# A change to a kernel

A Trainium2 kernel in raw Bass for eight cores. Each change is traced through the code before it is run; then its result is given, and at the end why.

## The inputs

From the reference program:

~~~python
kernel_name = 'mk_vit_tower_d1_tok_img256_r4_ca8fe8'
~~~

The reference program's inputs, by name, type and shape, before any split over the cores:

~~~text
x: float32 [16, 1, 224, 224]
L0_tok_W: float32 [64, 64]
L0_tok_b: float32 [64]
L0_attn_Wk: float32 [64, 64]
L0_attn_Wq: float32 [64, 64]
L0_attn_Wv: float32 [64, 64]
L0_attn_Wlr: float32 [64, 1]
L0_attn_blr: float32 [1]
L0_attn_Ws: float32 [2, 64, 64]
L0_attn_bs: float32 [2, 64]
L0_ffn_ln1_w: float32 [64]
L0_ffn_ln2_w: float32 [64]
L0_ffn_wq: float32 [64, 64]
L0_ffn_wk: float32 [32, 64]
L0_ffn_wv: float32 [32, 64]
L0_ffn_wo: float32 [64, 64]
L0_ffn_router_w: float32 [8, 64]
L0_ffn_w1: float32 [8, 170, 64]
L0_ffn_w2: float32 [8, 64, 170]
L0_ffn_w3: float32 [8, 170, 64]
~~~

## The kernel

This version passes the check below. Parts that the changes do not touch are left out, as marked.

~~~python
from contextlib import ExitStack
import numpy as np
import concourse.bass as bass
from concourse import mybir
F32 = mybir.dt.float32
F32R = mybir.dt.float32r
BF16 = mybir.dt.bfloat16
ALU = mybir.AluOpType
ACT = mybir.ActivationFunctionType
AX = mybir.AxisListType
IMAGES = 16
CORES = 8
OWN = IMAGES // CORES
SIDE = 28
TOK = SIDE * SIDE
TP = 112
NT = TOK // TP
D = 64
PATCH = 8
NH, NKV, HD = 4, 2, 16
# ... lines 21 to 26 left out
PAIR_W = 2 * MAIN + TAIL_W
CHUNKS = [(0, 4), (4, 7)]
HALF = IMAGES * TOK // 2
WIDE = 512
GROUP_W = [WIDE] * (HALF // WIDE) + [HALF % WIDE]
GROUPS = len(GROUP_W)
GROUP_AT = [sum(GROUP_W[:g]) for g in range(GROUPS)]
CHUNK = 128
BANK = 512
def key_chunks(qt):
    keys, n = (qt + 1) * TP, -(-(qt + 1) * TP // BANK)
    return [(k * keys // n, (k + 1) * keys // n) for k in range(n)]
FILLS = sum(len(key_chunks(qt)) for qt in range(NT)) * NH
# ... lines 40 to 54 stand in the diff
C_FOLD = C_DEN + 128
C_LOW64 = C_FOLD + 64
C_LOW32 = C_LOW64 + 1
C_MAXROW = C_LOW32 + 1
C_RANK = C_MAXROW + NH
C_ALL = C_RANK + NT * NE
F_TOK, F_KV, F_W1, F_W1T, F_KT, F_COLS = 0, D, 3 * D, 4 * D, 5 * D, 7 * D
F_BTOK, F_B0, F_B1, F_BLR, F_WLR = range(F_COLS, F_COLS + 5)
F_ALL = F_COLS + 5
# ... lines 64 to 70 stand in the diff
            src = (out * 2 + r // 64) * HD + d
            low = part % 2 if out < 2 else part // 2
            c[src, (C_SELL if low else C_SELH) + out * 128 + r] = 1
    for p in range(PAIRS):
        for r in range(128):
            e = 2 * p + r // 64
            c[e, C_PAIR + p * 128 + r] = 1
            c[32 + e, C_PAIR + p * 128 + r] = 1
    for r in range(128):
        c[32 * (r // 32) + HD, C_DEN + r] = 1
    c[:, C_FOLD:C_FOLD + 64] = np.concatenate([np.eye(64), np.eye(64)])
# ... lines 82 to 85 left out
    c[:, C_RANK:C_RANK + NT * NE] = np.tile(np.arange(NE, 0, -1), NT)
# ... lines 87 to 92 left out
    inv = 1.0 / 10000.0 ** (np.arange(0, HD, 2, dtype=np.float32) / HD)
    freqs = np.outer(np.arange(TOK, dtype=np.float32), inv)
    emb = np.concatenate([freqs, freqs], -1)
    sign = np.where(np.arange(HD) < HD // 2, -1, 1).astype(np.float32)
    cos = np.tile(np.cos(emb).T, (NH + NKV, 1))
    sin = np.tile((np.sin(emb) * sign).T, (NH + NKV, 1))
    return c, np.stack([cos, sin], 1).astype(np.float32)
# ... lines 100 to 106 left out
        ins.then_inc(self.sem, 1)
        self.eng.wait_ge(self.sem, self.base + self.n)
def vit_block(nc, A):
    ctx = ExitStack()
    with ctx:
        def sb(name, shape, dt=F32):
            return ctx.enter_context(nc.sbuf_tensor(name, shape, dt))
        def sem(name):
            return ctx.enter_context(nc.semaphore(name))
        con = sb("con", [128, C_ALL])
# ... lines 117 to 124 stand in the diff
        nws = sb("nws", [128, 2, D + 1])
        wq_pair = sb("wq_pair", [128, 128])
        centre = sb("centre", [128, D])
        ln_bias = sb("ln_bias", [128, 2])
        NV = NKV * HD
        NA = 2 * QK
        NB = NE
        araw = sb("araw", [128, NA + NV])
        attnw = sb("attnw", [128, NA + NV])
        rraw = sb("rraw", [128, NB])
# ... lines 135 to 153 left out
        rows = [TP, NT, D]
        st = each("st", [TP, 8, NT])
        st2 = sb("st2", [TP, 8, NT])
        kx = each("kx", [Q_ROWS, NKV, TOK], F32R)
# ... lines 158 to 166 left out
        wide = lambda name: first(name, [128, WIDE])
# ... lines 168 to 176 left out
        hsq, logv, rs1 = [[wide(f"{n}_{k}") for k in range(2)] for n in ("hsq", "logv", "rs1")]
        error, dz2f, dsum, dz1f = [wide(n) for n in ("error", "dz2f", "dsum", "dz1f")]
        si2, t2, si2m, u2 = [wide(n) for n in ("si2", "t2", "si2m", "u2")]
        alr_rows = first("alr_rows", [128, 2 * HALF // CHUNK])
        si1, u1 = [[wide(f"{n}_{k}") for k in range(2)] for n in ("si1", "u1")]
        t1, si1m = wide("t1"), wide("si1m")
# ... lines 183 to 185 left out
        own_mid = [first(f"own_mid{i}", rows) for i in range(OWN)]
        own_sq = [first(f"own_sq{i}", rows) for i in range(OWN)]
        first_room.close()
        h2, x2 = each("h2", rows), each("x2", rows)
        qx = each("qx", [Q_ROWS, NH, TOK], F32R)
        pv = each("pv", [128, TOK])
        yn = sb("yn", [128, TOK])
        sq2 = sb("sq2", rows)
# ... lines 194 to 214 left out
        zz = sb("zz", [128, 2, 448])
        zacc = sb("zacc", [128, TOK])
        P = ctx.enter_context(nc.psum_tensor("P", [128, 8, BANK], F32))
        B_DZ, B_Z1, B_KMV, B_Z2, B_DA, B_XS = 0, 2, 3, 4, 5, 6
        GRAD_AT = BANK // 2
        flat = P[:, :, :].rearrange("p b n -> p (b n)")
# ... lines 221 to 227 left out
        def in_turn(order, **stages):
            for name in order:
                next(stages[name], None)
            for stage in stages.values():
# ... lines 232 to 235 left out
        def second_pass(recall, memory, prepare, residual, maxima, shift, scores, after, route, spread, experts, finish):
            in_turn(ATTENTION_TURN, o=recall(), m=memory(), p=prepare(0), q=prepare(1), d=residual(), x=maxima(0), u=shift(0),
# ... lines 238 to 240 left out
        signals = {
            "loaded": "each of FIRST_LOADS has landed",
            "own_in": "the patch weights and this core's own patches have landed",
            **{f"patch_in{k}": f"sync: part {k} of all images' patches has landed" for k in range(PATCH_LOADS)},
            "later_loaded": "each of LATER_LOADS has landed",
            "pool_set": "Pool: one memset done (Pool's own order)",
            "first_set": "Pool: the memsets that the first stage reads are done",
            "set_done": "Pool: the remaining memsets are done",
            "dve_steps": "DVE: one step of a chain of dependent DVE instructions done",
            "bias_ps": "PE: mean of the patch bias",
            "fold_w_ps": "PE: both layers' weights folded with the key projection",
# ... lines 252 to 258 stand in the diff
            "hsq_ready": "ACT: their squares",
            "var_ps": "PE: variance of each token, on every feature's row",
            "log_ready": "ACT: ln(variance + eps)",
            "rs1_ready": "ACT: 1 / standard deviation",
            "x1f_ready": "DVE: normalised tokens, over the group's patches",
            "own_ps": "PE: own image's tokens, token-major",
            "own_saved": "ACT: the same in SBUF",
            "own_var": "DVE: their variance",
            "own_rstd": "Pool: their 1 / standard deviation",
            "own_ready": "DVE: own image's normalised tokens",
# ... lines 269 to 271 left out
            "early_ps": "PE: the tokens' part of layer 2's pre-activation (odd counts), of the error (even counts)",
            "kmv_ps": "PE: keys - values + silu of layer 1",
# ... lines 274 to 280 left out
            "dsum_ready": "DVE: the same with the skip path's part",
            "slope1": "DVE: layer 1's slope",
            "grad_added": "DVE: group g's part of the weight gradients, added in SBUF",
            "dz1_ready": "DVE: layer 1's gradient, feature-major",
            "xs_turned": "PE: tokens (odd counts), silu of layer 1 (even counts) turned to rows",
            "xs_saved": "ACT: those rows in SBUF",
            "alr_ready": "ACT: tanh of the learning-rate logits",
            "dz_turned": "PE: a layer's gradient turned to rows",
            "dz_saved": "DVE: those rows times the learning rate",
# ... lines 290 to 292 left out
            "nws_ready": "DVE: updated weights and biases",
# ... lines 294 to 299 left out
            "attnw_ready": "ACT: the attention's weights times its norm's",
# ... lines 301 to 314 left out
            "h2_saved": "DVE: an image's part of it in SBUF",
            "rest_ps": "PE: a chunk of the normalised tokens, token-major",
            "rest_saved": "ACT: an image's part of it in SBUF",
            "qx_zero": "Pool: rows below the queries zeroed",
            "smax_ps": "PE: one block of masked scores",
            "smax_read": "DVE: its row maximum",
            "max_ready": "DVE: all row maxima of an image",
            "mxt_ps": "PE: a chunk's maxima as rows",
            "mrow_act": "ACT: one head's maxima row, chunk 0",
            "mrow_dve": "DVE: one head's maxima row, chunk 1",
            "st_ps": "PE: two heads' shifted scores, keys on partitions",
            "exp_done": "ACT: their exponentials",
            "diag_done": "Pool: future keys of a diagonal block zeroed",
            "pv_ps": "PE: a piece's weighted values and sums",
            "pv_saved": "ACT: a chunk of them in SBUF",
            "den_ps": "PE: each head's sum on all its rows",
# ... lines 331 to 342 left out
            "xmh_ready": "ACT: its high part",
# ... lines 344 to 347 left out
            "wt_ready": "DVE: the experts' weights by token",
            "wt_ps": "PE: the same turned to rows",
            "wth_ready": "ACT: their high part",
# ... lines 351 to 355 left out
            "bw_ps": "PE: a pair's routing weights on its rows",
            "bw_saved": "ACT: the same in SBUF",
            "y_ps": "PE: w2 products of a pair",
            "z_ready": "DVE: w2 products times routing weights",
            "z_added": "Pool: pairs summed so far (4 a chunk)",
            "fold_ps": "PE: both experts of each pair summed, token rows",
# ... lines 362 to 364 left out
        S = {name: sem(name) for name in signals}
        in_prepare = {
            "qk_ps": "PE: queries and keys of a chunk, then values",
            "rope_read": "DVE: a chunk's two products with cos and sin",
            "rope_done": "DVE: their sum",
            "qkh_ready": "ACT: its high part",
            "qkl_ready": "DVE: its low part",
            "v_saved": "ACT: the values in SBUF",
            "spread0_ps": "PE: chunk 0 of two heads' rows",
            "spread1_ps": "PE: chunk 1 of two heads' rows",
            "rows0_ready": "chunk 0 of those rows in SBUF",
# ... lines 376 to 383 stand in the diff
            return 4 * i + (0 if c else 2)
        def spread_bank(i, o):
            return 4 * i + (2 if o == 1 else 0)
        OWN_FROM = 4
        OWN_BANK = [4 + (OWN_FROM + 2 + i) % 4 for i in range(OWN)]
        SHIFT_BANK = 6
        SPREAD_BANK = [4, 0]
        XT_BANK = B_DZ
        H_BANK = [B_Z2, B_KMV]
        QUERY_BANK = [B_Z1, 1]
# ... lines 394 to 397 left out
        def spread_rows(eng, copy, i, o, c):
            dst, first, b = kx[i] if o == 2 else qx[i], 0 if o == 2 else 2 * o, spread_bank(i, o) + c
            eng.wait_ge(SP[i][f"spread{c}_ps"], o + 1)
            copy(dst[0:64, first, tok_cols(c)], P[0:64, b, 0:width(c)])
            copy(dst[0:64, first + 1, tok_cols(c)],
                 P[64:128, b, 0:width(c)]).then_inc(SP[i][f"rows{c}_ready"], 1)
# ... lines 404 to 406 left out
        for k in range(2 * PAIRS):
            part = slice(k * PAIR_W, (k + 1) * PAIR_W)
            SPLIT.append((mraw[:, part], wmh[:, part], wml[:, part], 1))
        FIRST_LOADS = ((fraw[:], A["fw"]), (con[:, 0:C_FIRST], A["con"][:, 0:C_FIRST]), (ws[:], A["ws"]))
        LATER_LOADS = ((con[:, C_FIRST:], A["con"][:, C_FIRST:]), (rope[:], A["rope"]), (wq_pair[:], A["wq"]),
# ... lines 412 to 433 left out
        def _(pool):
# ... lines 435 to 438 left out
            for i in range(OWN):
                settings += [(v1[i][:], 0.0), (mx[i][:], 0.0), (kx[i][64:, :, :].bitcast(F32), 1.0),
# ... lines 441 to 448 left out
            half = con[0:TP, C_HALF:C_HALF + NT]
# ... lines 450 to 457 left out
            def recall():
                pool.wait_ge(S["nws_ready"], 1)
                for k in range(OWN):
                    nc.gpsimd.memset(qx[k][64:, :, :].bitcast(F32), 0.0).then_inc(S["qx_zero"], 1)
# ... lines 462 to 466 left out
            def residual():
                pool.wait_ge(S["qx_zero"], OWN)
                pool.wait_ge(SP[1]["qkl_ready"], 2)
# ... lines 470 to 472 left out
                    pool.wait_ge(S["xrs_ready"], 2 + c + 1)
                    if c:
                        pool.wait_ge(S["xln_ready"], c)
                    nc.gpsimd.tensor_tensor(xln[:, cols], xc[:, cols], rs_ln[:, cols], ALU.mult).then_inc(S["xln_ready"], 1)
                pool.wait_ge(S["xln_ready"], 2)
                yield
            def maxima(i):
                yield
            def shift(i):
# ... lines 482 to 487 stand in the diff
                        for hp in range(2):
                            pool.wait_ge(S["exp_done"], i * 22 + 2 * n + hp + 1)
                            d = pt[0:TP, (11 * i + n) % 2, 2 * hp:2 * hp + 2, kb * TP:(kb + 1) * TP]
                            nc.gpsimd.affine_select(out=d, in_=d, compare_op=ALU.is_ge, fill=0.0, base=0,
                                                    pattern=[[0, 2], [1, TP]], channel_multiplier=-1
                                                    ).then_inc(S["diag_done"], 1)
                    yield
            def after(i):
                for k in range(2):
# ... lines 497 to 505 left out
            def experts(j):
                for n in range(27):
                    if n % 3 == 2 and n > 2:
# ... lines 509 to 518 left out
                        before = zz[:, 0, 0:w] if p == 1 else zacc[:, cols]
                        ins = nc.gpsimd.tensor_tensor(zacc[:, cols], before, zz[:, g % 2, 0:w], ALU.add)
# ... lines 521 to 525 left out
        def _(pe):
            mm = nc.tensor.matmul
            def transposes(src, rows, b, ready):
                for c, (t0, t1) in enumerate(CHUNKS):
                    for t in range(t0, t1):
                        last = nc.tensor.transpose(P[0:rows, b + c, (t - t0) * TP:(t - t0 + 1) * TP],
# ... lines 532 to 535 left out
            mm(P[:, 4, 0:1], con[:, C_MEAN:C_MEAN + 128], fraw[:, F_BTOK:F_BTOK + 1],
               start=True, stop=True).then_inc(S["bias_ps"], 1)
            for l in range(2):
                last = mm(P[:, 5, l * D:(l + 1) * D], fraw[0:D, F_KT:F_KT + 2 * D], ws[0:D, l, 0:D], start=True, stop=True)
            last.then_inc(S["fold_w_ps"], 1)
            mm(P[0:D, 6, 0:D], con[0:D, C_LESS0:C_LESS0 + D], fraw[0:D, F_KV:F_KV + D],
               start=True, stop=True).then_inc(S["less0_ps"], 1)
            def tiled(b, lhs, rhs, ready):
                for t in range(NT):
                    last = mm(P[0:TP, b, t * D:(t + 1) * D], lhs(t), rhs, start=True, stop=True)
# ... lines 546 to 551 left out
            def same_half(bank, weights, moving, g, first, last):
                for r in halves:
                    ins = mm(P[r, bank, 0:GROUP_W[g]], weights(r), moving[r, :], start=first, stop=last)
                return ins
            def other_half(bank, weights, moving, g, first, last):
                for k, r in enumerate(halves):
                    ins = mm(P[halves[1 - k], bank, 0:GROUP_W[g]], weights[r, :], moving[r, :], start=first, stop=last)
# ... lines 559 to 566 left out
            def variances(g):
# ... lines 568 to 572 left out
                same_half(4 + g % 4, lambda r: con[r, C_MEAN + r.start:C_MEAN + r.stop], hsq[g % 2][:, 0:GROUP_W[g]], g, True,
# ... lines 574 to 584 left out
            def to_rows(src, g, banks, at, weights, turned_back):
                for j in range(GROUP_W[g] // CHUNK):
                    for k, r in enumerate(halves):
                        for c in halves:
                            tok = slice(j * CHUNK + c.start, j * CHUNK + c.stop)
                            last = mm(P[c, banks[k], at + j * D:at + (j + 1) * D], src[r, tok], weights(r),
                                      start=True, stop=True)
                last.then_inc(S[turned_back], 1)
            def gradient(g):
# ... lines 594 to 596 left out
                for t in range(n):
                    for c in halves:
                        for k, r in enumerate(halves):
                            last = mm(P[c, B_DZ + 1 - k, GRAD_AT:GRAD_AT + 2 * D], xs_rows[g % 2][r, t, c],
# ... lines 601 to 664 left out
            mm(P[:, B_DA, 0:D], wk_less0[0:D, :], gsum[0:D, 0:D], start=True, stop=True)
            mm(P[:, B_DA + 1, 0:D], wk_less0[:], gsum[:, D:2 * D], start=True, stop=True)
            for l in range(2):
                for half in range(2):
                    last = mm(P[half * D:(half + 1) * D, BIAS_BANK, l:l + 1], gsum[0:1, l * D:(l + 1) * D], ident[0:1, 0:1],
# ... lines 670 to 672 left out
            def by_image(bank, weights, moving, c, first=True, last=True):
                for r in halves:
                    ins = mm(P[r, bank, 0:width(c)], weights(r), moving[r, tok_cols(c)], start=first, stop=last)
# ... lines 676 to 689 left out
            def memory():
# ... lines 691 to 693 left out
                for c, (t0, t1) in enumerate(CHUNKS):
# ... lines 695 to 699 left out
                    by_image(VAR_BANK + c, lambda r: con[r, C_MEAN + r.start:C_MEAN + r.stop], xsq, c).then_inc(S["xvar_ps"], 1)
                yield
                pe.wait_ge(S["attnw_ready"], 1)
                for c in range(2):
# ... lines 704 to 709 left out
                    for k in range(2):
                        for i, r in enumerate(halves):
                            last = mm(P[0:QK, qk_bank(i, c) + k, 0:width(c)], attnw[r, k * QK:(k + 1) * QK],
                                      xa[r, tok_cols(c)], start=True, stop=True)
                            if k:
                                last.then_inc(SP[i]["qk_ps"], 1)
# ... lines 716 to 718 left out
            def prepare(i):
                b = 4 * i
                S = SP[i]
# ... lines 722 to 726 left out
                for t in range(NT):
                    last = mm(P[0:TP, b + 2, t * NV:(t + 1) * NV], xa[halves[i], t * TP:(t + 1) * TP], attnw[halves[i], NA:NA + NV],
# ... lines 729 to 734 left out
                for o in range(3):
                    for c in range(2):
# ... lines 737 to 741 left out
                        if o == 2:
                            pe.wait_ge(S[f"rows{c}_ready"], 1)
                        bank = spread_bank(i, o) + c
                        mm(P[:, bank, 0:width(c)], sel[0:QK, o, :], qkh[i][:, tok_cols(c)], start=True, stop=False)
                        mm(P[:, bank, 0:width(c)], sel[0:QK, 3 + o, :], qkl[i][:, tok_cols(c)], start=False,
                           stop=True).then_inc(S[f"spread{c}_ps"], 1)
                    yield
            def residual():
                for c, (t0, t1) in enumerate(CHUNKS):
                    pe.wait_ge(SP[1][f"rows{c}_ready"], 2)
                    pe.wait_ge(S["xln_ready"], c + 1)
                    for t in range(t0, t1):
                        last = nc.tensor.transpose(P[0:TP, REST_BANK + c, (t - t0) * 128:(t - t0 + 1) * 128],
                                                   xln[:, t * TP:(t + 1) * TP], ident)
                    last.then_inc(S["rest_ps"], 1)
# ... lines 757 to 785 stand in the diff
            def shift(i):
                for c, (t0, t1) in enumerate(CHUNKS):
                    if c == 0:
                        pe.wait_ge(S["smax_read"], FILLS * i + EARLY_FILLS)
                    else:
                        pe.wait_ge(S["max_ready"], i + 1)
                    if i:
                        pe.wait_ge(S["pv_saved"], c + 1)
                    else:
                        pe.wait_ge(S["rest_saved"], 2 * OWN)
                    for t in range(t0, t1):
                        last = mm(P[64:96, SHIFT_BANK + c, (t - t0) * TP:(t - t0 + 1) * TP], mx[i][:, t, :],
                                  ident[0:TP, 0:TP], start=True, stop=True)
# ... lines 799 to 819 stand in the diff
                    if q0 == kb * TP:
                        pe.wait_ge(S["diag_done"], 14 * i + 2 * kb + 2)
                    c = n >= EARLY_PIECES
                    for h in range(NH):
# ... lines 824 to 837 stand in the diff
                    pe.wait_ge(S["smax_read"], FILLS * OWN)
                pe.wait_ge(S["pv_saved"], 2 * i + 2)
                for c in range(2):
                    mm(P[:, DEN_BANK[i] + c, 0:width(c)], con[:, C_DEN:C_DEN + 128], pv[i][:, tok_cols(c)], start=True,
                       stop=True).then_inc(S["den_ps"], 1)
                yield
                pe.wait_ge(S["yn_ready"], 2 * i + 2)
                if i:
                    pe.wait_ge(S["wts_ready"], 2)
                tiled(b, lambda t: yn[:, t * TP:(t + 1) * TP], wo[:], S["wo_ps"])
                yield
            def route(i):
# ... lines 850 to 854 left out
                for t in range(NT):
                    last = mm(P[0:TP, b, t * 2 * NE:(t + 1) * 2 * NE], xm[i][:, t * TP:(t + 1) * TP], wr[:],
# ... lines 857 to 863 left out
            def experts(j):
                def up(n):
                    c, p, k = n // 12, n // 3 % 4, n % 3
                    m = TAIL_W if k == 2 else MAIN
                    for b, ready, freed in ((2, "h1_ps", "silu_done"), (4, "h3_ps", "hh_ready")):
                        if n >= 2:
                            pe.wait_ge(S[freed], 24 * j + n - 1)
                        elif n == 0 and b == 2 and not j:
                            pe.wait_ge(S["exp_done"], 22 * OWN)
                        if n == 0 and b == 2:
                            pe.wait_ge(S["xm_ready"], 2 * j + 2)
                        elif n == 0 and b == 4:
# ... lines 876 to 881 left out
                        for w in (wmh, wml):
                            last = mm(P[0:m, b + n % 2, 0:width(c)], w[:, o:o + m], xm[j][:, tok_cols(c)],
                                      start=(w is wmh), stop=(w is wml))
                        last.then_inc(S[ready], 1)
                def down(g):
# ... lines 887 to 893 left out
                    mm(P[:, 7, 0:w], selp[:, p, :], wts[j][:, tok_cols(c)], start=True,
# ... lines 895 to 898 left out
                    elif not j:
                        pe.wait_ge(S["den_log"], 2 * OWN)
                    for e in range(2):
                        mm(P[64 * e:64 * e + 64, 6, 0:w], w2[:, 3 * p + e, :], hh[:, g % 2, e, 0:w], start=True,
                           stop=False)
                    for e in range(2):
                        last = mm(P[64 * e:64 * e + 64, 6, 0:w], w2[64 * e:64 * e + TAIL, 3 * p + 2, :],
# ... lines 906 to 913 left out
            def finish(j):
                for c, (t0, t1) in enumerate(CHUNKS):
# ... lines 916 to 921 left out
                    for t in range(t0, t1):
                        last = mm(fold_out(end, c, t - t0), zacc[:, t * TP:(t + 1) * TP],
                                  con[:, C_FOLD:C_FOLD + 64], start=True, stop=not end)
                    if end:
                        pe.wait_ge(S["z_ready"], 8 * OWN)
                        for t in range(t1 - t0):
                            last = mm(fold_out(end, c, t), zz[:, 1, t * TP:(t + 1) * TP],
                                      con[:, C_FOLD:C_FOLD + 64], start=False, stop=True)
# ... lines 930 to 933 left out
        def _(act):
            copy = lambda out, in_: nc.scalar.activation(out, in_, ACT.Copy)
            def evacuate(dst, rows, b, ps, ready, i, per, n, S=S):
                for c in range(2):
                    act.wait_ge(S[ps], i * per + n + c)
                    copy(dst[0:rows, tok_cols(c)], P[0:rows, b + c, 0:width(c)]).then_inc(S[ready], 1)
# ... lines 940 to 947 left out
            def rows_saved(dst, first, at, w, n, skip=0):
                act.wait_ge(S["xs_turned"], n)
                m = w // CHUNK
                rows = dst[:, 0:2 * m, first + skip:first + D].rearrange("p (h j) f -> p h j f", h=2)
                copy(rows, row_tiles(at, w)[:, :, :, skip:]).then_inc(S["xs_saved"], 1)
# ... lines 953 to 1046 left out
            def prepare(i):
                if i:
                    yield
                for c in range(2):
                    act.wait_ge(SP[i]["rope_done"], c + 1)
                    copy(qkh[i][:, tok_cols(c)], qk[i][:, tok_cols(c)]).then_inc(SP[i]["qkh_ready"], 1)
# ... lines 1053 to 1056 left out
                act.wait_ge(SP[i]["qk_ps"], 3)
                copy(v1[i][:, :, :, 0:HD], P[0:TP, 4 * i + 2, 0:NT * NV].rearrange("p (t g d) -> p t g d", g=NKV, d=HD)
                     ).then_inc(SP[i]["v_saved"], 1)
# ... lines 1060 to 1073 left out
            def shift(i):
                act.wait_ge(S["mxt_ps"], 2 * i + 1)
                for h in range(NH):
                    nc.scalar.activation(qx[i][64:96, h, tok_cols(0)], P[64:96, SHIFT_BANK, 0:width(0)], ACT.Copy,
                                         scale=con[64:96, C_MAXROW + h:C_MAXROW + h + 1]
                                         ).then_inc(S["mrow_act"], 1)
                yield
                yield
            def scores(i):
                def saved(c, pieces):
                    act.wait_ge(S["pv_ps"], 11 * i + pieces)
# ... lines 1085 to 1092 stand in the diff
                        m = 22 * i + 2 * n + hp
                        act.wait_ge(S["st_ps"], m + 1)
                        b = (m % 2) * 2
# ... lines 1096 to 1104 stand in the diff
                    cols = tok_cols(c)
                    act.wait_ge(S["den_ps"], 2 * i + c + 1)
                    nc.scalar.activation(yn[:, cols], P[:, DEN_BANK[i] + c, 0:width(c)], ACT.Ln).then_inc(S["den_log"], 1)
                    act.wait_ge(S["den_log"], 2 * i + c + 1)
                    nc.scalar.activation(yn[:, cols], yn[:, cols], ACT.Exp, scale=-1.0).then_inc(S["rden_ready"], 1)
                yield
            def route(i):
                if i:
                    act.wait_ge(S["wts_ready"], 2 * i)
                evacuate(xmh, 128, AFTER_BANK[i], "xd2_ps", "xmh_ready", i, 2, 1)
# ... lines 1115 to 1143 left out
        def _(dve):
# ... lines 1145 to 1149 left out
            def variance(src, centre, var, link, st, sq, xc=None):
                if centre:
                    link(V.reduce_sum(st[:, 0, :], src, axis=AX.X))
                    link(V.scalar_tensor_tensor(xc, over_tiles(st[:, 0, :]), -1.0 / D, src, ALU.mult, ALU.add))
                    src = xc
                link(V.tensor_tensor(sq, src, src, ALU.mult))
                link(V.reduce_sum(st[:, 5, :], sq, axis=AX.X))
                V.tensor_scalar(st[:, 2, :], st[:, 5, :], 1.0 / D, EPS_LN if centre else EPS_RMS, ALU.mult,
                                ALU.add).then_inc(var, 1)
            dve.wait_ge(S["loaded"], 16 * len(FIRST_LOADS))
            dve.wait_ge(S["first_set"], 1)
            link(V.reduce_sum(fmean[:], fraw[:, F_TOK:F_TOK + D], axis=AX.X))
            link(V.tensor_scalar(fmean[:], fmean[:], -1.0 / D, None, ALU.mult))
            V.tensor_scalar(w_tok, fraw[:, F_TOK:F_TOK + D], fmean[:], None, ALU.add)
# ... lines 1164 to 1172 left out
            for n, r in enumerate(halves):
                V.tensor_copy(w_turn[r, 1:], con[r, C_ID + n * D + 1:C_ID + (n + 1) * D])
# ... lines 1175 to 1178 left out
            for half in range(2):
                V.tensor_copy(wk_less0[D:2 * D, half * D:(half + 1) * D], con[D:2 * D, C_ID + D:C_ID + 2 * D])
            for r in halves:
                V.tensor_tensor(centre[r, :], ident[r, r], con[r, C_MEAN + r.start:C_MEAN + r.stop], ALU.subtract)
# ... lines 1183 to 1187 left out
            for g in range(GROUPS):
                if g in OWN_AT:
                    i = OWN_AT.index(g)
                    dve.wait_ge(S["own_saved"], i + 1)
                    variance(h_of[i], True, S["own_var"], link, st[i], own_sq[i][:], own_mid[i][:])
                dve.wait_ge(S["rs1_ready"], g + 1)
                V.scalar_tensor_tensor(x1f[:, cols_of(g)], P[:, g % 4, 0:GROUP_W[g]], bias_tok[:],
                                       rs1[g % 2][:, 0:GROUP_W[g]], ALU.add, ALU.mult).then_inc(S["x1f_ready"], 1)
            for i in range(OWN):
                dve.wait_ge(S["own_rstd"], i + 1)
                V.tensor_tensor(x1_of[i], own_mid[i][:], over_tiles(st[i][:, 3, :]), ALU.mult).then_inc(S["own_ready"], 1)
            dve.wait_ge(S["later_loaded"], 16 * len(LATER_LOADS))
# ... lines 1200 to 1207 stand in the diff
                V.tensor_tensor(dsum[:, 0:w], P[:, B_DA, 0:w], error[:, 0:w], ALU.add).then_inc(S["dsum_ready"], 1)
                dve.wait_ge(S["slope1"], g + 1)
                dve.wait_ge(S["dsum_ready"], g + 1)
                V.scalar_tensor_tensor(dz1f[:, 0:w], u1[g % 2][:, 0:w], -2.0, dsum[:, 0:w], ALU.add,
                                       ALU.mult).then_inc(S["dz1_ready"], 1)
            def slope1(g):
                w, k = GROUP_W[g], g % 2
                dve.wait_ge(S["curve1"], 3 * g + 3)
                V.scalar_tensor_tensor(u1[k][:, 0:w], t1[:, 0:w], -1.0, si1m[:, 0:w], ALU.add,
                                       ALU.mult).then_inc(S["slope1"], 1)
            def add_gradient(g):
                dve.wait_ge(S["grad_ps"], g + 1)
                src = P[:, B_DZ:B_DZ + 2, GRAD_AT:GRAD_AT + 2 * D]
                if g:
                    dve.wait_ge(S["grad_added"], g)
                    ins = V.tensor_tensor(gparts[:], gparts[:], src, ALU.add)
# ... lines 1224 to 1226 left out
            def weighted_rows(g, first, n):
# ... lines 1228 to 1236 left out
                V.scalar_tensor_tensor(dst, rates, 1.0, src, ALU.add, ALU.mult).then_inc(S["dz_saved"], 1)
            for g in range(GROUPS):
# ... lines 1239 to 1248 left out
                V.tensor_tensor(error[:, 0:w], P[:, B_KMV, 0:w], si2[:, 0:w], ALU.add).then_inc(S["kmv_used"], 1)
                dve.wait_ge(S["curve2"], 3 * g + 3)
                V.scalar_tensor_tensor(u2[:, 0:w], t2[:, 0:w], -1.0, si2m[:, 0:w], ALU.add,
# ... lines 1252 to 1254 left out
                V.scalar_tensor_tensor(dz2f[:, 0:w], u2[:, 0:w], -2.0, error[:, 0:w], ALU.add,
# ... lines 1256 to 1270 left out
            V.tensor_tensor(gsum[:], gparts[:, 0, :], gparts[:, 1, :], ALU.add).then_inc(S["gsum_ready"], 1)
# ... lines 1272 to 1275 left out
            link(V.tensor_scalar(gtmp[:], gtmp[:], EPS_ADAM, None, ALU.add))
# ... lines 1277 to 1284 left out
            def low_parts(dst, high, low, b, given, ready, i, S=S):
                r = dst.shape[0]
                for c in range(2):
                    dve.wait_ge(S[given], 2 * i + c + 1)
                    V.scalar_tensor_tensor(dst[:, tok_cols(c)], high[:, tok_cols(c)].bitcast(F32),
                                           con[0:r, low:low + 1], P[0:r, b + c, 0:width(c)], ALU.mult,
                                           ALU.add).then_inc(S[ready], 1)
            post = Steps(dve, S["post_steps"])
            router = Steps(dve, S["route_steps"])
            def recall():
                for c in range(2):
# ... lines 1296 to 1298 left out
                    V.tensor_tensor(recall_1[:, cols], silu_1[:, cols], queries[:, cols], ALU.add).then_inc(S["a1_ready"], 1)
                dve.wait_ge(S["h_saved"], 2)
                for c in range(2):
                    cols = tok_cols(c)
                    dve.wait_ge(S["a1_ready"], c + 1)
                    V.tensor_tensor(with_1[:, cols], recall_1[:, cols], h_own[:, cols], ALU.add).then_inc(S["with_1"], 1)
                for c in range(2):
# ... lines 1306 to 1308 left out
                    V.tensor_tensor(recall_2[:, cols], with_1[:, cols], silu_2[:, cols], ALU.add).then_inc(S["recalled"], 1)
# ... lines 1310 to 1322 left out
            def prepare(i):
                for c in range(2):
                    cols, b = tok_cols(c), qk_bank(i, c)
                    dve.wait_ge(SP[i]["qk_ps"], c + 1)
                    V.tensor_tensor(qk[i][:, cols], P[0:QK, b, 0:width(c)], rope[:, 0, cols], ALU.mult)
                    V.tensor_tensor(qk_sin[i][:, cols], P[0:QK, b + 1, 0:width(c)], rope[:, 1, cols],
                                    ALU.mult).then_inc(SP[i]["rope_read"], 1)
                    dve.wait_ge(SP[i]["rope_read"], c + 1)
                    V.tensor_tensor(qk[i][:, cols], qk[i][:, cols], qk_sin[i][:, cols], ALU.add).then_inc(SP[i]["rope_done"], 1)
                    yield
                for c in range(2):
                    cols = tok_cols(c)
                    dve.wait_ge(SP[i]["qkh_ready"], c + 1)
                    V.tensor_tensor(qkl[i][:, cols], qk[i][:, cols], qkh[i][:, cols].bitcast(F32),
                                    ALU.subtract).then_inc(SP[i]["qkl_ready"], 1)
                yield
                for o in range(3):
                    if not i:
                        spread_rows(dve, V.tensor_copy, i, o, 1)
                    yield
            def residual():
                yield
            def maxima(i):
                f = 0
                for qt in range(NT):
# ... lines 1348 to 1356 stand in the diff
                V.tensor_tensor(mx[i][:, 4:NT, 0:NH], mx[i][:, 4:NT, 0:NH], mx2[i][:],
                                ALU.max).then_inc(S["max_ready"], 1)
                yield
            def scores(i):
                yield
            def shift(i):
                yield
                dve.wait_ge(S["mxt_ps"], 2 * i + 2)
                for h in range(NH):
                    V.tensor_scalar(qx[i][64:96, h, tok_cols(1)], P[64:96, SHIFT_BANK + 1, 0:width(1)],
                                    con[64:96, C_MAXROW + h:C_MAXROW + h + 1], None,
                                    ALU.mult).then_inc(S["mrow_dve"], 1)
                yield
            rank = con[0:TP, C_RANK:C_RANK + NT * NE].rearrange("p (t e) -> p t e", e=NE)
            def after(i):
# ... lines 1372 to 1381 left out
                V.tensor_tensor(x2[i][:], x2[i][:], tiles(b), ALU.add).then_inc(S["wo_used"], 1)
# ... lines 1383 to 1385 left out
                V.tensor_tensor(h2[i][:], h2[i][:], x2[i][:], ALU.add).then_inc(S["rest_ready"], 1)
# ... lines 1387 to 1391 left out
            def route(i):
# ... lines 1393 to 1399 left out
                link(V.tensor_tensor(rs(2), rs(2), lg[:, :, 1, :], ALU.add))
                link(V.reduce_max(st2[:, 0, :], rs(2), axis=AX.X))
# ... lines 1402 to 1404 left out
                link(V.reduce_sum(st2[:, 1, :], rs(1), axis=AX.X))
# ... lines 1406 to 1409 left out
                for k in range(2):
                    link(V.reduce_max(st2[:, 4 + k, :], src, axis=AX.X))
# ... lines 1412 to 1414 left out
                    link(V.reduce_max(st2[:, 6, :], rs(3), axis=AX.X))
                    link(V.tensor_tensor(rs(4 + k), rank, over_tiles(st2[:, 6, :], NE), ALU.is_equal))
                    if k == 0:
                        link(V.scalar_tensor_tensor(rs(2), rs(4), -2.0, rs(1), ALU.mult, ALU.add))
                        src = rs(2)
                    yield
                link(V.tensor_tensor(rs(5), rs(5), rs(4), ALU.add))
                link(V.tensor_tensor(rs(1), rs(1), rs(5), ALU.mult))
                link(V.reduce_sum(st2[:, 6, :], rs(1), axis=AX.X))
                yield
                link(V.tensor_scalar(st2[:, 6, :], st2[:, 6, :], EPS_TOP, None, ALU.add))
# ... lines 1426 to 1433 left out
            def experts(j):
                for n in range(27):
# ... lines 1436 to 1446 left out
                    if n % 3 == 2 and n > 2:
# ... lines 1448 to 1453 left out
                        V.tensor_tensor(zz[:, g % 2, 0:w], bw[:, g % 2, 0:w], P[:, 6, 0:w],
                                        ALU.mult).then_inc(S["z_ready"], 1)
                    yield
            def finish(j):
                for c, (t0, t1) in enumerate(CHUNKS):
                    dve.wait_ge(S["rest_ready"], j + 1)
                    dve.wait_ge(S["fold_ps"], 2 * j + c + 1)
                    folded = P[0:TP, 2:2 + t1 - t0, 0:D] if (j, c) == LAST_GROUP[:2] else P[0:TP, c, 0:(t1 - t0) * D].rearrange("p (t f) -> p t f", f=D)
                    V.tensor_tensor(x2[j][:, t0:t1, :], h2[j][:, t0:t1, :], folded, ALU.add).then_inc(S["out_ready"], 1)
                    yield
            second_pass(recall, memory, prepare, residual, maxima, shift, scores, after, route, spread, experts, finish)
# ... lines 1465 to 1473 stand in the diff
    first, end = LOAD_FROM[k], LOAD_FROM[k + 1]
    return GROUP_AT[first], GROUP_AT[end - 1] + GROUP_W[end - 1]
def cols_of(g):
    return slice(GROUP_AT[g], GROUP_AT[g] + GROUP_W[g])
PIECES = [(kb, kb * TP, 448) for kb in range(4)] + [(kb, max(448, kb * TP), TOK) for kb in range(NT)]
EARLY_PIECES = 4
EARLY_FILLS = 4 * NH
LAST_GROUP = (OWN - 1, len(CHUNKS) - 1, PAIRS - 1)
def lay_out(x, L0_tok_W, L0_tok_b, L0_attn_Wk, L0_attn_Wq, L0_attn_Wv, L0_attn_Wlr, L0_attn_blr, L0_attn_Ws,
# ... lines 1483 to 1486 left out
    halves = np.concatenate([patches[:, :HALF], patches[:, HALF:]], 0)
    twice = lambda a: np.concatenate([a, a], 0)
    col = lambda a: a.reshape(1, -1)
    zero = lambda *s: np.zeros(s, np.float32)
    same = lambda a: a.reshape(-1, 1)
    fw = np.concatenate([twice(L0_tok_W.T), twice(L0_attn_Wk), twice(L0_attn_Wv), twice(L0_attn_Ws[1]),
                         twice(L0_attn_Ws[1].T), twice(L0_attn_Wk.T), twice(L0_attn_Wk.T), twice(same(L0_tok_b)),
                         twice(same(L0_attn_bs[0])), twice(same(L0_attn_bs[1])),
                         np.repeat(L0_attn_blr.reshape(1, 1), 2 * D, 0), twice(L0_attn_Wlr)], 1)
    half = HD // 2
    swap = (np.arange(QK) // HD) * HD + (np.arange(QK) % HD + half) % HD
    wqk = np.concatenate([L0_ffn_wq, L0_ffn_wk], 0)
    attnw = np.concatenate([wqk, wqk[swap], L0_ffn_wv], 0).T
# ... lines 1500 to 1504 left out
    w13 = np.concatenate(pairs, 0).T
# ... lines 1506 to 1514 left out
    con, rope = shape_constants()
    out = {
        "con": con, "rope": rope, "patches": halves, "own": patches, "fw": fw,
        "tokw": np.concatenate([L0_tok_W.T, col(L0_tok_b), zero(D - 1, D)], 0),
        "ws": np.concatenate([twice(L0_attn_Ws.transpose(1, 0, 2)), twice(L0_attn_bs.T)[:, :, None]], 2),
        "wq": np.concatenate([np.concatenate([L0_attn_Wq, zero(D, D)], 1), np.concatenate([zero(D, D), L0_attn_Wq], 1)], 0),
        "attnw": attnw, "router": L0_ffn_router_w.T, "lnw": np.stack([L0_ffn_ln1_w, L0_ffn_ln2_w], 1),
        "w13": w13, "w2": w2, "wo": wo,
    }
    return {k: np.ascontiguousarray(v) for k, v in out.items()}
def kernel(**inputs):
    import concourse.bacc as bacc
    from concourse.bass_utils import run_bass_kernel_spmd
    arrays = lay_out(**{k: np.asarray(v) for k, v in inputs.items()})
# ... lines 1529 to 1535 left out
    maps = [{**{f"in_{k}": v for k, v in arrays.items()}, "in_own": np.ascontiguousarray(own[:, c])}
            for c in range(CORES)]
    r = run_bass_kernel_spmd(nc, maps, core_ids=list(range(CORES)))
    return np.concatenate([r.results[c]["out_tokens"].reshape(OWN, TOK, D) for c in range(CORES)], 0)
~~~

## The check

Each version is built for the chip and then run in the instruction-level simulator with its race detector on. The run must end, and the outputs must be finite and agree with the reference within bounds. A version can fail by a data race, a semaphore race, a deadlock, NaN or inf, wrong values, a read of memory that it has not written, or a refusal by the build. The simulator fills memory that was never written with NaN and refuses most reads of bytes that still belong to an earlier tile.

## Change 1, to the kernel above

~~~diff
--- before.py
+++ after.py
@@ -40,15 +40,16 @@
 LEAST = 256
 LR, WD, MAX_ALR, EPS_ADAM = 0.001, 0.01, 0.1, 1e-8
 EPS_LN, EPS_RMS, EPS_TOP = 1e-5, 1e-6, 1e-9
-NEG = -1e30
+NEG, LOWEST = -1e30, -3e38
 Q_ROWS = 128
+STRIP = 448
 C_ID = 0
 C_MEAN = C_ID + 128
 C_LESS0 = C_MEAN + 128
 C_HALF = C_LESS0 + D
 C_FIRST = C_HALF + NT
 C_MASK = C_FIRST
-C_SELH = C_MASK + TP
+C_SELH = C_MASK + STRIP
 C_SELL = C_SELH + 3 * 128
 C_PAIR = C_SELL + 3 * 128
 C_DEN = C_PAIR + PAIRS * 128
@@ -64,7 +65,7 @@
 def shape_constants():
     c = np.zeros((128, C_ALL), np.float32)
     c[:, C_ID:C_ID + 128] = np.eye(128)
-    c[:TP, C_MASK:C_MASK + TP] = np.triu(np.full((TP, TP), NEG), 1)
+    c[:TP, C_SELH - TP:C_SELH] = np.triu(np.full((TP, TP), NEG), 1)
     for out in range(3):
         for r in range(128):
             part, d = (r % 64) // 16, r % 16
@@ -117,8 +118,7 @@
         rope = sb("rope", [QK, 2, TOK])
         sel = sb("sel", [128, 6, 128], F32R)
         selp = sb("selp", [40, PAIRS, 128], F32R)
-        idb = sb("idb", [TP, TP], BF16)
-        maskb = sb("maskb", [TP, TP], BF16)
+        masked = sb("masked", [TP, 2, STRIP])
         ident = con[:, C_ID:C_ID + 128]
         tokw = sb("tokw", [128, D])
         ws = sb("ws", [128, 2, D + 1])
@@ -252,7 +252,6 @@
             "less0_ps": "PE: Wk with feature 0's row taken off the others",
             "centre_ready": "DVE: centred patch weights and bias",
             "fw_ready": "DVE: the folded first-pass weights",
-            "masks_ready": "DVE: selection, identity and causal mask copies",
             "high_parts": "ACT: high part of weight block n (SPLIT)",
             "weights_split": "DVE: low part of weight block n (SPLIT)",
             "hc_ps": "PE: centred tokens of group g",
@@ -376,8 +375,7 @@
             "rows1_ready": "chunk 1 of those rows in SBUF",
         }
         SP = [{name: sem(f"{name}_{i}") for name in in_prepare} for i in range(OWN)]
-        def fill_bank(i, f):
-            return f % 4 if not i and f < EARLY_FILLS else 4 + f % 2
+        RING = [[0, 1, 2, 3], [4, 5]]
         AFTER_BANK = [4, 0]
         DEN_BANK = [4, 6]
         def qk_bank(i, c):
@@ -482,6 +480,7 @@
                 yield
             def scores(i):
                 for n, (kb, q0, q1) in enumerate(PIECES):
+                    yield
                     if n:
                         yield
                     if q0 == kb * TP:
@@ -757,29 +756,21 @@
                 yield
             def maxima(i):
                 pe.wait_ge(S["qx_zero"], OWN)
-                pe.wait_ge(S["masks_ready"], 1)
+                if i:
+                    for c in range(2):
+                        pe.wait_ge(SP[1][f"rows{c}_ready"], 3)
                 pe.wait_ge(SP[i]["rows0_ready"], 3)
                 pe.wait_ge(SP[i]["rows1_ready"], 3)
-                f = 0
+                ring, f = RING[i], 0
                 for qt in range(NT):
                     for h in range(NH):
                         for k0, k1 in key_chunks(qt):
-                            if not i and f < EARLY_FILLS:
-                                if f >= 4:
-                                    pe.wait_ge(S["smax_read"], f - 3)
-                            elif not i and f < EARLY_FILLS + 2:
-                                for c in range(2):
-                                    pe.wait_ge(SP[1][f"rows{c}_ready"], 3)
-                            else:
-                                pe.wait_ge(S["smax_read"], FILLS * i + f - 1)
+                            if f >= len(ring):
+                                pe.wait_ge(S["smax_read"], FILLS * i + f + 1 - len(ring))
                             wide = max(k1 - k0, LEAST)
-                            diag = max(k0, qt * TP)
-                            o = fill_bank(i, f) * BANK - k0
-                            last = mm(flat[0:TP, o + k0:o + k0 + wide], qx[i][:, h, qt * TP:(qt + 1) * TP],
-                                      kx[i][:, h // 2, k0:k0 + wide], start=True, stop=diag >= k1)
-                            if diag < k1:
-                                last = mm(flat[0:TP, o + diag:o + k1], idb[:],
-                                          maskb[:, diag - qt * TP:k1 - qt * TP], start=False, stop=True)
+                            o = ring[f % len(ring)] * BANK
+                            last = mm(flat[0:TP, o:o + wide], qx[i][:, h, qt * TP:(qt + 1) * TP],
+                                      kx[i][:, h // 2, k0:k0 + wide], start=True, stop=True)
                             last.then_inc(S["smax_ps"], 1)
                             f += 1
                             yield
@@ -799,21 +790,22 @@
                     last.then_inc(S["mxt_ps"], 1)
                     yield
             def scores(i):
-                def weights(n):
+                def weights(n, hp):
                     kb, q0, q1 = PIECES[n]
-                    for hp in range(2):
-                        m = 22 * i + 2 * n + hp
-                        if n == 0:
-                            pe.wait_ge(S["mrow_act"], 4 * i + 2 * hp + 2)
-                        if n == EARLY_PIECES:
-                            pe.wait_ge(S["mrow_dve"], 4 * i + 2 * hp + 2)
-                        if m >= 2:
-                            pe.wait_ge(S["exp_done"], m - 1)
-                        for j in range(2):
-                            first_q = min(q0, q1 - LEAST)
-                            last = mm(P[0:TP, (m % 2) * 2 + j, 0:q1 - first_q], kx[i][:, hp, kb * TP:(kb + 1) * TP],
-                                      qx[i][:, 2 * hp + j, first_q:q1], start=True, stop=True)
-                        last.then_inc(S["st_ps"], 1)
+                    m = 22 * i + 2 * n + hp
+                    if n == 0:
+                        pe.wait_ge(S["mrow_act"], 4 * i + 2 * hp + 2)
+                    if n == EARLY_PIECES:
+                        pe.wait_ge(S["mrow_dve"], 4 * i + 2 * hp + 2)
+                    if m >= 2:
+                        pe.wait_ge(S["exp_done"], m - 1)
+                    else:
+                        pe.wait_ge(S["smax_read"], FILLS)
+                    for j in range(2):
+                        first_q = min(q0, q1 - LEAST)
+                        last = mm(P[0:TP, (m % 2) * 2 + j, 0:q1 - first_q], kx[i][:, hp, kb * TP:(kb + 1) * TP],
+                                  qx[i][:, 2 * hp + j, first_q:q1], start=True, stop=True)
+                    last.then_inc(S["st_ps"], 1)
                 def values(n):
                     kb, q0, q1 = PIECES[n]
                     pe.wait_ge(S["exp_done"], 22 * i + 2 * n + 2)
@@ -824,14 +816,14 @@
                         last = mm(P[32 * h:32 * h + 32, 6 + c, q0 - 448 * c:q1 - 448 * c], v1[i][:, kb, h // 2, :],
                                   pt[0:TP, (11 * i + n) % 2, h, q0:q1], start=(kb == 0), stop=(kb == (6 if c else 3)))
                     last.then_inc(S["pv_ps"], 1)
-                weights(0)
-                yield
-                for n in range(1, len(PIECES) + 1):
+                for n in range(len(PIECES) + 1):
                     if n < len(PIECES):
-                        weights(n)
-                    yield
-                    values(n - 1)
-                    yield
+                        for hp in range(2):
+                            weights(n, hp)
+                            yield
+                    if n:
+                        values(n - 1)
+                        yield
             def after(i):
                 b = AFTER_BANK[i]
                 if not i:
@@ -1085,8 +1077,6 @@
                     copy(pv[i][:, tok_cols(c)], P[:, 6 + c, 0:width(c)]).then_inc(S["pv_saved"], 1)
                 for n, (kb, q0, q1) in enumerate(PIECES):
                     unread = max(0, q0 - (q1 - LEAST))
-                    if n:
-                        yield
                     if 11 * i + n >= 2:
                         act.wait_ge(S["pv_ps"], 11 * i + n - 1)
                     for hp in range(2):
@@ -1096,9 +1086,11 @@
                         nc.scalar.activation(pt[0:TP, (11 * i + n) % 2, 2 * hp:2 * hp + 2, q0:q1],
                                              P[0:TP, b:b + 2, unread:unread + q1 - q0], ACT.Exp,
                                              scale=float(HD) ** -0.5).then_inc(S["exp_done"], 1)
+                        yield
                     if n == EARLY_PIECES + 1:
                         saved(0, EARLY_PIECES)
-                    yield
+                    if n:
+                        yield
                 saved(1, len(PIECES))
             def after(i):
                 for c in range(2):
@@ -1200,8 +1192,6 @@
             dve.wait_ge(S["set_done"], 1)
             V.tensor_copy(sel[:], con[:, C_SELH:C_SELH + 768].rearrange("p (o r) -> p o r", o=6))
             V.tensor_copy(selp[:], con[0:40, C_PAIR:C_PAIR + PAIRS * 128].rearrange("p (o r) -> p o r", o=PAIRS))
-            V.tensor_copy(idb[:], con[0:TP, C_ID:C_ID + TP])
-            V.tensor_copy(maskb[:], con[0:TP, C_MASK:C_MASK + TP]).then_inc(S["masks_ready"], 1)
             def before_first(g):
                 w = GROUP_W[g]
                 dve.wait_ge(S["da_ps"], g + 1)
@@ -1348,9 +1338,16 @@
                     for h in range(NH):
                         for k0, k1 in key_chunks(qt):
                             dve.wait_ge(S["smax_ps"], FILLS * i + f + 1)
-                            o = fill_bank(i, f) * BANK
+                            o = RING[i][f % len(RING[i])] * BANK
                             part = mx2[i][:, qt - 4, h:h + 1] if k0 else mx[i][:, qt, h:h + 1]
-                            V.reduce_max(part, flat[0:TP, o:o + k1 - k0], axis=AX.X).then_inc(S["smax_read"], 1)
+                            if k1 == (qt + 1) * TP:
+                                if FILLS * i + f >= 2:
+                                    dve.wait_ge(S["smax_read"], FILLS * i + f - 1)
+                                V.tensor_tensor_reduce(masked[:, f % 2, 0:k1 - k0], flat[0:TP, o:o + k1 - k0],
+                                                       con[0:TP, C_SELH - (k1 - k0):C_SELH], 1.0, LOWEST, ALU.add, ALU.max,
+                                                       accum_out=part).then_inc(S["smax_read"], 1)
+                            else:
+                                V.reduce_max(part, flat[0:TP, o:o + k1 - k0], axis=AX.X).then_inc(S["smax_read"], 1)
                             f += 1
                             yield
                 dve.wait_ge(S["smax_read"], FILLS * i + FILLS)
@@ -1465,9 +1462,9 @@
 LOAD_FROM = [0, 1, 3, 6, 9, GROUPS]
 PATCH_LOADS = len(LOAD_FROM) - 1
 OWN_AT = (7, 10)
-ATTENTION_TURN = ("omm" + "ppppqppq" + "xxxxq" * 3 + "xxxqxdu" + "xxxxx" + "sxxx" * 6 + "sxxu" +
-                  "yyyy" + "sysysys" * 4 + "t" + "yyyyy" + "zyyy" * 6 + "zyyt" +
-                  "za" + "zza" * 2 + "za" + "zzr" * 2 + "zr" * 5 + "rrr" + "zzw")
+ATTENTION_TURN = ("omm" + "ppppqppq" + "xxxxq" * 4 + "xxd" + "x" * 8 + "u" + "x" * 15 +
+                  "sysyu" + "syysysy" * 8 + "sysys" + "ysysys" + "y" * 5 + "zyzt" +
+                  "zz" + "za" + "zzzza" * 2 + "zza" + "zzzzr" * 2 + "zzr" * 5 + "rrrw")
 EXPERT_TURN = "ae" + "eea" * 3 + "eeer" * 2 + "er" * 7 + "eev"
 EXPERT_TURN2 = "eeefef" + "e" * 15 + "g"
 def load_columns(k):
~~~

### Trace

1. The diff, hunk by hunk.
- Constants: LOWEST and STRIP=448 are added; the mask strip in `con` grows from 112 to 448 columns, and C_SELH and later offsets move by 336.
- `shape_constants`: the triangle moves to the last 112 columns before C_SELH.
- SBUF: `idb` and `maskb` go, and `masked` [112, 2, 448] fp32 arrives.
- Semaphore `masks_ready` is removed.
- `fill_bank` becomes `RING = [[0,1,2,3],[4,5]]`.
- Pool `scores` gains one yield per piece.
- PE `maxima`: the mask matmul goes, and the bank and wait formulas change.
- PE `scores`: one head pair per yield, with a new wait on `smax_read`.
- ACT `scores`: a yield after each head pair.
- DVE: the mask copies go, and the last chunk of each row uses `tensor_tensor_reduce`.
- ATTENTION_TURN is a new string.

2. Mask geometry. Key chunks are (0, 112(qt+1)) for qt 0..3, then (0,280),(280,560); (0,336),(336,672); (0,392),(392,784). That gives FILLS=(4+6)*4=40. Does the strip cover the widest last chunk? Widths are 112 to 448 and 280, 336, 392, so `C_SELH - (k1 - k0)` never falls below C_MASK. The last 112 columns are the triangle, and they match keys qt*112 to (qt+1)*112. The strip belongs to `con[:, C_FIRST:]`, which DVE awaits by `later_loaded`. The mask is right.

3. `V.tensor_tensor_reduce(masked[:, f % 2, ...], flat..., con...)`: one PSUM tensor input and one SBUF tensor input. The Trainium skill's PSUM page allows VectorE at most one PSUM tensor input, so the operands are legal. LOWEST=-3e38 is finite in fp32. Reuse of `masked`: fill F waits for F-1, so fills 0..F-2 have finished, and F-2 was the last possible writer of that slot. No WAW gap is left there. The builder method's own signature is not printed.

4. Rings. Image 0, f=4 writes bank 0 after `smax_read` >= 1, so fill 0 was read; f=39 writes bank 3 after 36, so fill 35 was read. Image 1, f=2 writes bank 4 after 41; f=39 waits for 40+40-2=78, so fill 77 was read. Do image 0's late fills now meet the scores in banks 0-3? The scores' m=0 and m=1 wait for `smax_read` >= FILLS, so every image 0 fill has been read. Image 1's first fills in banks 4 and 5 follow `rows{c}_ready` >= 3 of image 1, as required by the third spread in those banks.

5. Removed waits: `masks_ready` guarded `maskb` and `idb`, which have no reader left. It also placed PE after `set_done` and the loads; the `rows` waits pass through DVE copies issued later, so that part still follows.

6. Now the string, as each engine pulls it. The stages seen: `x=maxima(0), u=shift(0)`. The remaining keyword names are partly left out, but the old string shows them: 16 y's precede the first `t`, which equals EARLY_FILLS; `s` is pulled 23 times, as the old PE scores need; y totals 4+12+5+18+2=41. So y is maxima(1), t is shift(1), s is scores(0) and z is scores(1).
New x count: 16+2+8+15=41, the 40 fills and the final maximum. The q's number 2+4=6, all before `d`, as in the old string. The first u comes after 26 x's, more than 16, and after `d`. The second u is in `"sysyu"`, after all 41 x's, when `max_ready` can be 1. Image 0 starts soundly: PE weights(0,0) wants `mrow_act` >= 2, given by ACT at the first u.

7. Does image 1 start the same way? After `"ysysys" + "y" * 5` the string has `"zyzt"`. No `t` stands before this, and there is only one `t` in the whole string, where the old one had two.
PE, first z: `weights(0, 0)` with i=1 runs `pe.wait_ge(S["mrow_act"], 4 * i + 2 * hp + 2)`, a wait for 6. Who raises `mrow_act`? ACT `shift(i)`, four times per image. After shift(0) it is 4. The next four come from ACT `shift(1)`, pulled at `t`, after both z's.
ACT, first z: `act.wait_ge(S["pv_ps"], 11 * i + n - 1)` wants 10, then `act.wait_ge(S["st_ps"], m + 1)` with m=22 wants 23. `st_ps` reaches 22 in image 0, and the 23rd increment is the matmul behind PE's wait. ACT therefore never reaches `t`. PE also issues the `mxt_ps` matmuls of shift(1), which ACT's shift(1) waits for (3), only at `t`, after its own blocked wait.
The cycle is closed: PE waits for mrow_act 6, ACT waits for st_ps 23, and each missing increment sits behind the wait. It depends on no timing.

8. The later part of the string, briefly. With i=1, PE `weights(4, 0)` wants `mrow_dve` >= 6, which needs the second pull of DVE `shift(1)`. No second `t` exists before the sweep that follows the string, so this would stall too.

9. The s count: 2+24+3+3=32. PE scores have 2+30+1=33 yields, with values(10) at pull 33. ACT scores have 2+30=32 yields, and `saved(1, len(PIECES))` also runs at pull 33. Then `a`, PE after(0), waits for `pv_saved` >= 2, whose second increment is that late copy. This is a third cycle, again reached later. The y's come to 2+32+2+3+5+1=45 against 41 needed; the spare pulls do nothing because of `next(..., None)`. The z's are 2+2+1+8+2+8+10=33, which suffices.

10. Pool scores: a yield before each piece and one more for n>0, so pieces run at pulls 2, 5, 8 and so on. In image 0 piece 0 needs `exp_done` 1 and 2, available from ACT pulls 1 and 2, and no cycle arises there. PE values(0) at pull 5 wants `diag_done` 2, which Pool has posted by its third pull.

11. SBUF growth: `con` +1344 bytes, `masked` +3584, minus 448, so 4480 per partition. The full total cannot be formed from the printed lines.

12. Weighing. The mask, rings and `masked` slots close. The missing earlier `t` makes PE and ACT wait on each other at the first image 1 score, on every schedule, and the two further stalls would come after it. A build refusal over space or over the reduce call is possible but nothing printed shows one. The forecast is a deadlock.

Verdict before the run: it deadlocks (chance of passing: 4 in 100).

### Result

The version deadlocked.

~~~text
DeadlockException: Deadlock detected!
simulate(): machine quiescent with 22 timeline(s) still parked — deadlock:
  core 0 I-165: parked on SemWait { wait: SyncWait { sync_type: semaphore, id: 187, ant_name: Some("exp_done"), wait_mode: sem_ge_imm, wait_value: Some(23), wait_reg: None }, receive_overhead_ns: 35 }
  core 0 I-2317: parked on SemWait { wait: SyncWait { sync_type: semaphore, id: 184, ant_name: Some("mrow_act"), wait_mode: sem_ge_imm, wait_value: Some(6), wait_reg: None }, receive_overhead_ns: 12 }
  core 0 I-3458: parked on SemWait { wait: SyncWait { sync_type: semaphore, id: 186, ant_name: Some("st_ps"), wait_mode: sem_ge_imm, wait_value: Some(23), wait_reg: None }, receive_overhead_ns: 8 }
[cut]
~~~

## Trying a fix

Step 7 found this: PE's line is `mrow_act` at 6, ACT's is `st_ps` at 23, and Pool's `exp_done` at 23 follows from ACT. Step 9's missing 33rd `s` must be mended too, since the second `t` needs `pv_saved` 2. Inserting "st" before `"y" * 5` supplies both.

~~~diff
--- before.py
+++ after.py
@@ -1464,5 +1464,5 @@
 OWN_AT = (7, 10)
 ATTENTION_TURN = ("omm" + "ppppqppq" + "xxxxq" * 4 + "xxd" + "x" * 8 + "u" + "x" * 15 +
-                  "sysyu" + "syysysy" * 8 + "sysys" + "ysysys" + "y" * 5 + "zyzt" +
+                  "sysyu" + "syysysy" * 8 + "sysys" + "ysysys" + "st" + "y" * 5 + "zyzt" +
                   "zz" + "za" + "zzzza" * 2 + "zza" + "zzzzr" * 2 + "zzr" * 5 + "rrrw")
 EXPERT_TURN = "ae" + "eea" * 3 + "eeer" * 2 + "er" * 7 + "eev"
~~~

At the first `t`, 39 y's cover the wait for `smax_read` 56, and `pv_saved` 1 came at ACT's 17th `s`. Four more `mrow_act` counts then precede every `z`. The second `t` follows 41 y's and 33 s's, so `max_ready` 2 and `pv_saved` 2 are available. The 33 z's already suffice. The build evidently accepted the space and the reduce call. A race or wrong values in the unreached tail, whose lines are partly left out, remain the risk. Chance of passing: 88 in 100.

The patched version passed the check.

The pass confirms that one added `s` and one added `t` let the kernel end with right outputs; the patched version was not run on a chip. The patch cures the fault and gives up nothing of the change. "The second `t` follows 41 y's" is off: 45 pulls precede it, 41 with work. By the printed waits the added `t` could also stand earlier, after the 17th `s` and 16 y's. The added `s` had no run of its own.

## Why change 1 failed

The deciding rule comes from the code: an engine's stream runs in the order in which `in_turn` pulls the stages, and a wait holds everything behind it. A wait may be fed by a stage pulled later on another engine, but only if nothing ahead of the feeding instruction in that engine's stream depends, through any chain of waits, on what the wait holds back. Here the `mxt_ps` matmuls of shift(1) stood behind PE's own wait, and the `mrow_act` increments behind ACT's.

Before the change the string had one `t` before its first `z`, and 23 s's for stages that needed 23.

A chip would hang too, since the Trainium skill's page on debugging hangs lists unsatisfiable semaphore waits as a cause; this was not run.

The trace in hindsight. Step 7 decided it. Recounted: 32 s, 45 y, 33 z, 41 x (40 fills and the final maximum) and 4480 bytes all agree.

Step 6 inferred which stages y, z, s and t name, because those keyword names are left out; the message's values agree with it.

Steps 8 and 9 named two further stalls, which no run showed by themselves. The patched version has neither: it pulls `t` twice and `s` 33 times (2+24+3+3+1), so `saved(1, len(PIECES))` comes before both t's and before `a`.

The pass also settles step 12's doubts about space and the `tensor_tensor_reduce` call, for the build and the simulator only.

To carry over. When a hand-written turn string that interleaves generator stages on in-order engines is rewritten, count each letter against its stage's yields. Then follow every wait, not only a stage's first, to the instruction that signals it, and check that nothing ahead of that instruction in its engine's stream depends on the work that the wait holds back. Pulling the feeding stage before the waiting one is the simple way to arrange this.
